# A change to a kernel

A Trainium2 kernel in raw Bass. Each change is traced through the code before it is run; then its result is given, and at the end why.

## The inputs

The reference program's inputs, by name, type and shape:

~~~text
x: float32 [128, 64, 128]
ctx_1024: float32 [128, 64, 128]
L0_xattn_Wq: float32 [128, 128]
L0_xattn_bq: float32 [128]
L0_xattn_Wk: float32 [128, 128]
L0_xattn_bk: float32 [128]
L0_xattn_Wv: float32 [128, 128]
L0_xattn_bv: float32 [128]
L0_xattn_Wo: float32 [128, 128]
L0_xattn_bo: float32 [128]
L0_ffn_weight: float32 [128, 128]
L0_ffn_bias: float32 [128]
L0_ffn_so_conv_w: float32 [32, 4]
L0_ffn_so_conv_b: float32 [32]
L0_ffn_so_gamma: float32 [32]
L0_ffn_so_beta: float32 [32]
L0_ffn_so_lin_w: float32 [128, 32]
L0_ffn_so_lin_b: float32 [128]
L0_ffn_si_conv_w: float32 [32, 4]
L0_ffn_si_conv_b: float32 [32]
L0_ffn_si_gamma: float32 [32]
L0_ffn_si_beta: float32 [32]
L0_ffn_si_lin_w: float32 [128, 32]
L0_ffn_si_lin_b: float32 [128]
~~~

## The kernel

This version passes the check below. Parts that the changes do not touch are left out, as marked.

~~~python
from contextlib import ExitStack
import numpy as np
import concourse.bass as bass
from concourse import mybir
F32 = mybir.dt.float32
BF16 = mybir.dt.bfloat16
ALU = mybir.AluOpType
ACT = mybir.ActivationFunctionType
AX = mybir.AxisListType
BATCH, SEQ, DIM, HEADS = 128, 64, 128, 16
DH = DIM // HEADS
PAIRS = 4
GROUPS = BATCH // (2 * PAIRS)
TILES = GROUPS * PAIRS
GTOK = PAIRS * 2 * SEQ
HALF = PAIRS * SEQ
PARTS = 3
RUNS = (3, 2, 1)
ROWS = sum(RUNS) * DH
KROWS = ROWS + 2
VW = DH + 1
GATES = DIM // 4
TOPK = 32
LN_EPS = 1e-5
BN_EPS = 1e-5
SCALE = float(1.0 / np.sqrt(DH).astype(np.float32))
PICKED = -3.0e38
PT_RING = 4
STACKS = 3
CTX_RING = 4
STACK = 16 * 2 * len(RUNS)
MAXES = 16 * 2
WRITES = 16 * 2
RESTS = 10
def spread(a, n):
    start = a * 64 + {3: 0, 2: 1, 1: 1 + 2 * 2 * DH}[n]
    return slice(start, start + 2 * (n * DH - 1) + 1, 2)
def wait(eng, sem, value):
    if value > 0:
        eng.wait_ge(sem, value)
def build(nc, x, ctxT, wq, wk, wv, wo, bqk, bv, bo, bf, ffn_w, conv, gate_cols, lin_w, ident, minus_rows, ones_row, out):
    with ExitStack() as ctx:
        def sb(name, shape, dt=F32):
            return ctx.enter_context(nc.sbuf_tensor(name, shape, dt))
        def ps(name, shape, dt=F32):
            return ctx.enter_context(nc.psum_tensor(name, shape, dt))
        def sem(name):
            return ctx.enter_context(nc.semaphore(name))
        xr = sb("xr", [128, TILES, DIM])
        x2n = [sb(f"x2n{s}", [128, PAIRS, DIM]) for s in range(2)]
        gates = sb("gates", [2 * GATES + 1, TILES * 128])
        stacks = [sb(f"stacks{s}", [128, 2, HEADS, HALF], BF16) for s in range(STACKS)]
        qst = [stacks[s][:, 0, :, :] for s in range(STACKS)]
        kst = [stacks[s][:, 1, :, :] for s in range(STACKS)]
# ... lines 55 to 57 left out
        q32 = sb("q32", [128, GTOK])
        k32 = sb("k32", [128, GTOK])
        q_rest = sb("q_rest", [128, GTOK])
        k_rest = sb("k_rest", [128, GTOK])
        q_parts = sb("q_parts", [128, PARTS, GTOK], BF16)
        k_parts = sb("k_parts", [128, PARTS, GTOK], BF16)
# ... lines 64 to 71 left out
        mT = sb("mT", [64, 2, 128], BF16)
        st1 = sb("st1", [128, PAIRS, 6])
        st2 = sb("st2", [128, PAIRS, 6])
        ag1 = sb("ag1", [128, PAIRS, 2])
        ag2 = sb("ag2", [128, PAIRS, 2])
        ve1 = sb("ve1", [128, PAIRS])
        ve2 = sb("ve2", [128, PAIRS])
        rs1 = sb("rs1", [128, PAIRS])
        rs2 = sb("rs2", [128, TILES])
        nm1 = sb("nm1", [128, PAIRS])
        nm2 = sb("nm2", [128, TILES])
        gate_st = sb("gate_st", [2 * GATES, GROUPS, 6])
# ... lines 84 to 106 left out
            gated_x.append(room[:, 2048:2560].rearrange("p (t c) -> p t c", t=PAIRS))
            full_s.append(room[:, 2560:3072].rearrange("p (t c) -> p t c", t=PAIRS))
            y_sb.append(room[:, 3072:3584].rearrange("p (t c) -> p t c", t=PAIRS))
        scratch = [nc.dram_tensor(f"scratch{s}", (2, 8, 128, HALF), BF16).ap() for s in range(2)]
        xsT = q32
        yin = k32[:, :].rearrange("q (p c) -> q p c", p=PAIRS)
        top_first = [sb(f"top_first{s}", [128, 2 * PAIRS, 8]) for s in range(2)]
# ... lines 114 to 123 left out
        ps_logits = [[b[:, :, :].rearrange("q h t -> q (h t)").rearrange("q (t c) -> q t c", t=2) for b in banks] for banks in (ps_row, ps_col)]
        pv_flat = ps_pv[:, 0:HEADS * 2 * VW]
        pv_view = pv_flat.rearrange("q (h a v) -> q h a v", a=2, v=VW)
        id_in, qk_in, rest_in, rows_in = sem("id_in"), sem("qk_in"), sem("rest_in"), sem("rows_in")
        x_in = [sem(f"x_in{s}") for s in range(4)]
        ctx_in = [sem(f"ctx_in{s}") for s in range(CTX_RING)]
        moved = [sem(f"moved{s}") for s in range(STACKS)]
        q_out = [sem(f"q_out{s}") for s in range(2)]
        k_out = [sem(f"k_out{s}") for s in range(2)]
        m_moved = [[sem(f"m_moved{h}{s}") for s in range(STACKS)] for h in range(2)]
        pe_xT, pe_q, pe_k, pe_v = sem("pe_xT"), sem("pe_q"), sem("pe_k"), sem("pe_v")
        pe_row, pe_col, pe_pv = sem("pe_row"), sem("pe_col"), sem("pe_pv")
# ... lines 136 to 139 left out
        act_ln2, act_x2T, act_conv, act_gelu = (sem(f"act_{n}") for n in ("ln2", "x2T", "conv", "gelu"))
        dve_st1, dve_ag1, dve_st2, dve_ag2 = (sem(f"dve_{n}") for n in ("st1", "ag1", "st2", "ag2"))
        dve_max, dve_mhi, dve_m = sem("dve_max"), sem("dve_mhi"), sem("dve_m")
        dve_den, dve_attn, dve_x1, dve_gate = (sem(f"dve_{n}") for n in ("den", "attn", "x1", "gate"))
        dve_split, dve_bias = sem("dve_split"), sem("dve_bias")
        gp_qsplit = sem("gp_qsplit")
        dve_half, dve_idb, dve_frame = sem("dve_half"), sem("dve_idb"), sem("dve_frame")
        dve_ksplit, dve_ab = sem("dve_ksplit"), sem("dve_ab")
        dve_ve1, dve_nm1, dve_ve2, dve_nm2 = (sem(f"dve_{n}") for n in ("ve1", "nm1", "ve2", "nm2"))
        gp_rs1, gp_rs2, gp_split, gp_xb, gp_bn = (sem(f"gp_{n}") for n in ("rs1", "rs2", "split", "xb", "bn"))
        p2_x2T, p2_lin, p2_full, p2_xsT, p2_yin = (sem(f"p2_{n}") for n in ("x2T", "lin", "full", "xsT", "yin"))
# ... lines 151 to 156 left out
        FIRST, LAST = -3, GROUPS + 2
        def there(g):
            return 0 <= g < GROUPS
        def tile(tensor, g):
            return tensor[:, PAIRS * g:PAIRS * (g + 1), :]
        def upto(n):
            return min(n, GROUPS)
        def slot(g):
            return g % STACKS
        def uses(g):
            return g // STACKS + 1
        block = ctx.enter_context(nc.Block())
        @block.sync
        def _(sp):
            def load_x(g):
                if g >= 4:
                    wait(sp, dve_ag1, g - 3)
                sp.dma_start(tile(xr, g), tile(x, g)).then_inc(x_in[g % 4], 16)
            def load_ctx(g):
                wait(sp, pe_v, g - CTX_RING + 1)
                sp.dma_start(cT[g % CTX_RING][:, :, :, :], ctxT[:, g]).then_inc(ctx_in[g % CTX_RING], 16)
            load_x(0)
            load_ctx(0)
            sp.dma_start(idf[:, :], ident).then_inc(id_in, 16)
            for g in (1, 2):
                load_x(g)
                load_ctx(g)
            for dst, src in ((wv_sb, wv), (wo_sb, wo), (bv_wide, bv), (bo_row, bo), (conv_sb, conv), (gcol, gate_cols),
                             (wf_sb, ffn_w), (lin_sb, lin_w), (bf_row, bf)):
                sp.dma_start(dst[:, :], src).then_inc(rest_in, 16)
            sp.dma_start(gates[2 * GATES:2 * GATES + 1, :], ones_row).then_inc(rest_in, 16)
            for a in range(2):
                for s in range(STACKS):
                    sp.dma_start(kst[s][a * 64 + ROWS:a * 64 + KROWS, :, :].rearrange("r h t -> r (h t)"), minus_rows).then_inc(rows_in, 16)
            def write_parts(g, parts, first, done):
                s = g % 2
                if parts is k_parts:
                    wait(sp, dve_ksplit, 4)
                    wait(sp, gp_split, 4 * g)
                else:
                    wait(sp, dve_split, 4 * min(g + 1, 2))
                    wait(sp, gp_qsplit, 4 * (g - 1))
                if g >= 2:
                    wait(sp, moved[slot(g - 2)], STACK * uses(g - 2))
                for a in range(2):
                    sp.dma_start(scratch[s][a, first:first + PARTS].rearrange("n c t -> c n t"),
                                 parts[:, :, a * HALF:(a + 1) * HALF]).then_inc(done[s], 16)
            def stack(g):
                s, d = g % 2, slot(g)
                wait(sp, k_out[s], WRITES * (g // 2 + 1))
                wait(sp, q_out[s], WRITES * (g // 2 + 1))
                wait(sp, pe_col, 8 * (g - STACKS + 1))
                for n in RUNS:
                    for a in range(2):
                        if n == 1:
                            src = scratch[s][a, 0:2 * PARTS:2 * PARTS - 1]
                            src = src.rearrange("k (i h) t -> i k (h t)", h=HEADS)
                        else:
                            step = 2 * PARTS - n
                            src = scratch[s][a, 0:2 * step].rearrange("(k n) (i h) t -> k n i h t", k=2, h=HEADS)[:, 0:n]
                            src = src.rearrange("k n i h t -> (n i) k (h t)")
                        sp.dma_start(stacks[d][spread(a, n), :, :, :].rearrange("r k h t -> r k (h t)"), src).then_inc(moved[d], 16)
            def maxima(g, hp):
                wait(sp, act_mT, 2 * g + hp + 1)
                wait(sp, pe_col, 8 * (g - STACKS + 1))
                for a in range(2):
                    rows = slice(a * 64 + ROWS, a * 64 + KROWS)
                    sp.dma_start(qst[slot(g)][rows, :, hp * 128:(hp + 1) * 128],
                                 mT[a * 2 * HEADS:(a + 1) * 2 * HEADS, hp, :]).then_inc(m_moved[hp][slot(g)], 16)
            for t in range(FIRST, LAST + 1):
                if 3 <= t + 3 < GROUPS:
                    load_ctx(t + 3)
# ... lines 229 to 239 left out
            for g in range(GROUPS):
                if g < GROUPS - 1:
                    wait(sp, g2_sum, 4 * g + 4)
                else:
                    sp.wait_ge(d2_out, 4)
                sp.dma_start(tile(out, g), y_sb[g % 2][:, :, :]).then_inc(out_done[g % 2], 16)
            for s in range(2):
                sp.wait_ge(out_done[s], 16 * GROUPS // 2)
        @block.tensor
        def _(pe):
            def key_side(g, hp, j):
                s = slot(g)
                if j == 0:
                    wait(pe, m_moved[hp][s], MAXES * uses(g))
                if g < STACKS and hp == 0 and j == 0:
                    pe.wait_ge(rows_in, 16 * 2 * STACKS)
                wait(pe, act_exp, 8 * g + 4 * hp + 2 * j)
                for hh in range(HEADS // 2):
                    h = j * (HEADS // 2) + hh
                    for pp, a in ((0, 0), (1, 1), (1, 0), (0, 1)):
                        rows = slice(a * 64, a * 64 + KROWS)
                        cols = slice((2 * hp + pp) * SEQ, (2 * hp + pp + 1) * SEQ)
                        mm = pe.matmul(ps_col[a][pp * SEQ:(pp + 1) * SEQ, hh, :], kst[s][rows, h, cols], qst[s][rows, h, cols],
                                       start=True, stop=True)
                        if hh == HEADS // 2 - 1 and pp != a:
                            mm.then_inc(pe_col, 1)
            def values(g, hp, j):
                s = g % 2
# ... lines 268 to 278 left out
            def turn_attn(g, hp):
                wait(pe, dve_attn, 2 * g + hp + 1)
                wait(pe, dve_x1, 2 * g + hp)
                for a in range(2):
                    mm = pe.transpose(ps_mix[:, a * 128:(a + 1) * 128], attn[:, hp, a, :], idf[:, :])
                mm.then_inc(pe_attnT, 1)
            def out_proj(g, hp):
                wait(pe, act_attnT, 2 * g + hp + 1)
                for pp in range(2):
                    mm = pe.matmul(ps_mix[:, pp * DIM:(pp + 1) * DIM], attnT[:, hp, pp, :], wo_sb[:, :],
                                   start=True, stop=True)
                mm.then_inc(pe_out, 1)
            def query_side(g, hp, j):
                s = slot(g)
                if hp == 0 and j == 0:
                    wait(pe, moved[s], STACK * uses(g))
                wait(pe, dve_max, 8 * g + 4 * hp + 2 * j)
                for hh in range(HEADS // 2):
                    h = j * (HEADS // 2) + hh
                    for pp, a in ((0, 0), (1, 1), (1, 0), (0, 1)):
                        rows = slice(a * 64, a * 64 + ROWS)
                        cols = slice((2 * hp + pp) * SEQ, (2 * hp + pp + 1) * SEQ)
                        mm = pe.matmul(ps_row[a][pp * SEQ:(pp + 1) * SEQ, hh, :], qst[s][rows, h, cols], kst[s][rows, h, cols],
                                       start=True, stop=True)
                        if hh == HEADS // 2 - 1 and pp != a:
                            mm.then_inc(pe_row, 1)
            def turn_max(g, hp):
                wait(pe, dve_m, 2 * g + hp + 1)
                if hp == 0:
                    wait(pe, act_x2T, g - 2)
                else:
                    wait(pe, act_xT, upto(g + 4))
                pe.transpose(ps_turn[0:64, 0:64].bitcast(BF16), m_parts[:, hp, :, :, :].rearrange("q a x h -> q (a x h)"),
                             idb[:, :]).then_inc(pe_mT, 1)
            def keys(g):
                wait(pe, ctx_in[g % CTX_RING], 16 * (g // CTX_RING + 1))
                wait(pe, act_q, g)
                wait(pe, act_v, g - 2)
                wait(pe, act_conv, g - 5)
                pe.matmul(ps_proj[:, :], wk_sb[:, :], cT[g % CTX_RING][:, :, :, :].rearrange("c a p m -> c (a p m)"),
                          start=True, stop=True).then_inc(pe_k, 1)
            def queries(g):
                wait(pe, act_xT, g + 1)
                wait(pe, act_k, g + 1)
                pe.matmul(ps_proj[:, :], wq_sb[:, :], xnT[:, :, :, :].rearrange("c a p s -> c (a p s)"),
                          start=True, stop=True).then_inc(pe_q, 1)
            def values_in(g):
                wait(pe, act_q, upto(g + 3))
                for x in range(PAIRS):
                    a, hp = x // 2, x % 2
                    mm = pe.matmul(ps_proj[:, x * DIM:(x + 1) * DIM],
                                   cT[g % CTX_RING][:, a, 2 * hp:2 * hp + 2, :].rearrange("c p m -> c (p m)"), wv_sb[:, :],
                                   start=True, stop=True)
                mm.then_inc(pe_v, 1)
            def turn_x2(g):
                wait(pe, act_ln2, g + 1)
                wait(pe, act_mT, min(2 * g + 6, 2 * GROUPS))
                for p in range(PAIRS):
                    mm = pe.transpose(ps_turn[:, p * 128:(p + 1) * 128], x2n[g % 2][:, p, :], idf[:, :])
                mm.then_inc(pe_x2T, 1)
            def convolve(g):
                wait(pe, act_x2T, g + 1)
                wait(pe, act_v, upto(g + 4))
                wait(pe, act_conv, g)
                pe.matmul(ps_proj[0:2 * GATES, :], conv_sb[:, :], x2T[:, :], start=True, stop=True).then_inc(pe_conv, 1)
            def turn_x(g):
                wait(pe, act_ln1, g + 1)
                wait(pe, act_xT, g)
                wait(pe, act_mT, 2 * (g - 3) + 1)
                for p in range(PAIRS):
                    mm = pe.transpose(ps_turn[:, p * 128:(p + 1) * 128], xn[g % 2][:, p, :], idf[:, :])
                mm.then_inc(pe_xT, 1)
# ... lines 351 to 469 left out
        def _(act):
            def exp_half(g, b):
                wait(act, pe_col, 8 * g + b + 1)
                wait(act, pe_pv, 4 * g + (b - PT_RING) // 2 + 1)
                act.activation(pT[:, b % PT_RING, :, :], ps_col[b % 2][:, :, :], ACT.Exp, scale=SCALE).then_inc(act_exp, 1)
            def norm(g, dst, rs, nm, first):
                for p in range(PAIRS):
                    n = first + p
                    ins = act.activation(dst[:, p, :], xr[:, PAIRS * g + p, :], ACT.Identity, bias=nm[:, n:n + 1], scale=rs[:, n:n + 1])
                return ins
            def keys_out(g):
                wait(act, pe_k, g + 1)
                wait(act, dve_ksplit, 4 * min(g, 1))
                wait(act, gp_split, 4 * (g - 1))
                act.activation(k32[:, :], ps_proj[:, :], ACT.Identity, bias=bqk_sb[:, 1:2]).then_inc(act_k, 1)
            def queries_out(g):
                wait(act, pe_q, g + 1)
                wait(act, dve_split, 4 * min(g, 2))
                wait(act, gp_qsplit, 4 * (g - 2))
                act.activation(q32[:, :], ps_proj[:, :], ACT.Identity, bias=bqk_sb[:, 0:1]).then_inc(act_q, 1)
            def values_out(g):
                s = g % 2
                wait(act, pe_v, g + 1)
                wait(act, pe_pv, 4 * (g - 1))
                if g == 0:
                    act.wait_ge(dve_frame, 4)
                for half in range(2):
                    rows = slice(half * SEQ, (half + 1) * SEQ)
                    ins = act.activation(vx[s][rows, :, :, half * VW:half * VW + DH],
                                         ps_proj[rows, :].rearrange("k (p h i) -> k p h i", p=PAIRS, i=DH), ACT.Copy)
                ins.then_inc(act_v, 1)
            def max_out(g, hp):
                wait(act, pe_mT, 2 * g + hp + 1)
                if g >= 1:
                    wait(act, m_moved[hp][slot(g - 1)], MAXES * uses(g - 1))
                act.activation(mT[:, hp, :], ps_turn[0:64, 0:64].bitcast(BF16), ACT.Copy).then_inc(act_mT, 1)
            def attn_out(g, hp):
                wait(act, pe_attnT, 2 * g + hp + 1)
                act.activation(attnT[:, hp, :, :].rearrange("d p m -> d (p m)"), ps_mix[:, 0:256], ACT.Copy).then_inc(act_attnT, 1)
            for dst, src in ((wk_sb, wk), (bqk_sb, bqk), (wq_sb, wq)):
                act.dma_start(dst[:, :], src).then_inc(qk_in, 16)
            act.wait_ge(dve_half, 2)
            act.activation(nothing[:, 1:2], nothing[:, 0:1], ACT.Identity)
            act.wait_ge(qk_in, 48)
            keys_out(0)
            for t in range(FIRST, LAST + 1):
# ... lines 516 to 567 left out
            def again(g):
                wait(act, pe_x2T, GROUPS)
                wait(act, p2_x2T, g - 1)
                wait(act, g2_xs, g - 1)
                norm(g, x2n[g % 2], rs2, nm2, PAIRS * g).then_inc(a2_x2, 1)
# ... lines 573 to 584 left out
                    def left(p, gate):
                        part = picked[s][:, p, gate * DIM:(gate + 1) * DIM]
                        n = 2 * p + gate
                        return act.activation(part, part, ACT.Exp, bias=neg_max[s][:, n:n + 1])
# ... lines 589 to 647 left out
        def _(dve):
            def stats(g, st, ag, st_sem, ag_sem, used, used_count):
                wait(dve, ag_sem, g)
                for p in range(PAIRS):
                    ins = dve.bn_stats(st[:, p, :], xr[:, PAIRS * g + p, :])
                ins.then_inc(st_sem, 1)
                wait(dve, used, used_count)
                wait(dve, st_sem, g + 1)
                for p in range(PAIRS):
                    ins = dve.bn_aggr(ag[:, p, :], st[:, p, :])
                ins.then_inc(ag_sem, 1)
            def row_max(g, b):
                wait(dve, pe_row, 8 * g + b + 1)
                hp, j, a = b // 4, (b // 2) % 2, b % 2
                if b % 4 == 0:
                    wait(dve, dve_m, 2 * (g - 1) + hp + 1)
                dve.tensor_reduce(m32[:, hp, a, j * (HEADS // 2):(j + 1) * (HEADS // 2)], ps_row[a][:, :, :],
                                  AX.X, ALU.max).then_inc(dve_max, 1)
            def max_parts(g, hp):
                wait(dve, dve_max, 8 * g + 4 * hp + 4)
                wait(dve, pe_mT, 2 * (g - 1) + hp + 1)
                dve.tensor_copy(m_parts[:, hp, :, 0, :], m32[:, hp, :, :]).then_inc(dve_mhi, 1)
                wait(dve, dve_mhi, 2 * g + hp + 1)
                dve.tensor_tensor(m_parts[:, hp, :, 1, :], m32[:, hp, :, :], m_parts[:, hp, :, 0, :],
                                  ALU.subtract).then_inc(dve_m, 1)
            def normalise(g, hp):
                wait(dve, pe_pv, 4 * g + 2 * hp + 2)
                wait(dve, dve_attn, 2 * (g - 1) + hp + 1)
                dve.reciprocal(den[:, hp, :, :], pv_view[:, :, :, DH]).then_inc(dve_den, 1)
                wait(dve, pe_attnT, 2 * (g - 1) + hp + 1)
                wait(dve, dve_den, 2 * g + hp + 1)
                for a in range(2):
                    ins = dve.tensor_tensor(attn[:, hp, a, :].rearrange("q (h i) -> q h i", i=DH), pv_view[:, :, a, 0:DH],
                                            den[:, hp, :, a].unsqueeze(2).broadcast_to([128, HEADS, DH]), ALU.mult)
                ins.then_inc(dve_attn, 1)
            def residual(g, hp):
                wait(dve, pe_out, 2 * g + hp + 1)
                wait(dve, gp_xb, g + 1)
                part = xr[:, PAIRS * g + 2 * hp:PAIRS * g + 2 * hp + 2, :]
                dve.tensor_tensor(part, part, ps_mix[:, 0:2 * DIM].rearrange("q (p c) -> q p c", p=2), ALU.add).then_inc(dve_x1, 1)
            def split_queries(g):
                wait(dve, act_q, g + 1)
                if g >= 1:
                    wait(dve, q_out[(g - 1) % 2], WRITES * ((g - 1) // 2 + 1))
                wait(dve, dve_split, 4 * g)
                dve.tensor_copy(q_parts[:, 0, :], q32[:, :]).then_inc(dve_split, 1)
                wait(dve, dve_split, 4 * g + 1)
                dve.tensor_tensor(q_rest[:, :], q32[:, :], q_parts[:, 0, :], ALU.subtract).then_inc(dve_split, 1)
                wait(dve, dve_split, 4 * g + 2)
                dve.tensor_copy(q_parts[:, 1, :], q_rest[:, :]).then_inc(dve_split, 1)
                wait(dve, dve_split, 4 * g + 3)
                dve.tensor_tensor(q_parts[:, 2, :], q_rest[:, :], q_parts[:, 1, :], ALU.subtract).then_inc(dve_split, 1)
            def split_first_keys():
                dve.wait_ge(act_k, 1)
                dve.tensor_copy(k_parts[:, 2, :], k32[:, :]).then_inc(dve_ksplit, 1)
                dve.wait_ge(dve_ksplit, 1)
                dve.tensor_tensor(k_rest[:, :], k32[:, :], k_parts[:, 2, :], ALU.subtract).then_inc(dve_ksplit, 1)
                dve.wait_ge(dve_ksplit, 2)
                dve.tensor_copy(k_parts[:, 1, :], k_rest[:, :]).then_inc(dve_ksplit, 1)
                dve.wait_ge(dve_ksplit, 3)
                dve.tensor_tensor(k_parts[:, 0, :], k_rest[:, :], k_parts[:, 1, :], ALU.subtract).then_inc(dve_ksplit, 1)
            def urgent_rstd(g, ag, ve, rs, nm, ready, added, powered, done):
                wait(dve, ready, g + 1)
                dve.tensor_scalar(ve[:, :], ag[:, :, 1], LN_EPS, None, ALU.add).then_inc(added, 1)
                wait(dve, powered, 4 * g + 4)
                dve.scalar_tensor_tensor(nm, ag[:, :, 0], -1.0, rs, ALU.mult, ALU.mult).then_inc(done, 1)
            def first_stats(g):
                if there(g):
                    wait(dve, x_in[g % 4], 16 * (g // 4 + 1))
                    stats(g, st1, ag1, dve_st1, dve_ag1, gp_rs1, 4 * g)
            dve.memset(half_neg[:, :], -0.5).then_inc(dve_half, 1)
            dve.memset(nothing[:, :], 0.0).then_inc(dve_half, 1)
            for t in range(FIRST - 1, LAST + 2):
                if there(t - 1):
                    row_max(t - 1, 6)
                    row_max(t - 1, 7)
                    max_parts(t - 1, 1)
                if t == 0:
                    dve.tensor_copy(idb[:, :], idf[:, :]).then_inc(dve_idb, 1)
                    dve.wait_ge(pe_bias, 1)
                    dve.wait_ge(rest_in, 16 * RESTS)
                    dve.tensor_tensor(bo_row[:, :], bo_row[:, :], ps_mix[:, 0:DIM], ALU.add).then_inc(dve_bias, 1)
                if there(t - 2):
                    residual(t - 2, 0)
                if there(t - 4):
                    g = t - 4
                    wait(dve, act_conv, g + 1)
                    dve.bn_stats(gate_st[:, g, :], gates[0:2 * GATES, g * GTOK:(g + 1) * GTOK]).then_inc(dve_gate, 1)
                if there(t - 2):
                    normalise(t - 2, 1)
                if there(t):
                    row_max(t, 0)
                    row_max(t, 1)
                if t == FIRST + 1:
                    split_first_keys()
                if t < 0:
                    if there(t + 2) and t >= FIRST:
                        split_queries(t + 2)
                else:
                    first_stats(t + 4)
                if t == FIRST + 1:
                    for s in range(2):
                        dve.memset(vx[s][:, :, :, :].rearrange("k p h v -> k (p h v)"), 0.0).then_inc(dve_frame, 1)
                    dve.wait_ge(dve_frame, 2)
                    for s in range(2):
                        for a in range(2):
                            ins = dve.memset(vx[s][a * SEQ:(a + 1) * SEQ, :, :, a * VW + DH], 1.0)
                        ins.then_inc(dve_frame, 1)
                if there(t):
                    row_max(t, 2)
                    row_max(t, 3)
                    max_parts(t, 0)
                if there(t - 2):
                    residual(t - 2, 1)
                    wait(dve, dve_x1, 2 * (t - 2) + 2)
                    stats(t - 2, st2, ag2, dve_st2, dve_ag2, gp_rs2, 4 * (t - 2))
                    if t - 2 == GROUPS - 1:
                        last = slice(TILES - PAIRS, TILES)
                        urgent_rstd(GROUPS - 1, ag2, ve2, rs2[:, last], nm2[:, last], dve_ag2, dve_ve2, gp_rs2, dve_nm2)
                if there(t - 1):
                    normalise(t - 1, 0)
                if there(t):
                    row_max(t, 4)
                    row_max(t, 5)
                if t < 0:
                    first_stats(t + 4)
                    if t + 4 == 0:
                        urgent_rstd(0, ag1, ve1, rs1[:, :], nm1[:, :], dve_ag1, dve_ve1, gp_rs1, dve_nm1)
                        dve.wait_ge(dve_nm1, 1)
            dve.wait_ge(dve_gate, GROUPS)
            dve.bn_aggr(gate_ag[:, :], gate_st[:, :, :].rearrange("c g n -> c (g n)")).then_inc(dve_gate, 1)
            dve.wait_ge(dve_gate, GROUPS + 1)
            dve.tensor_scalar(gate_ab[:, 0:1], gate_ag[:, 1:2], BN_EPS, None, ALU.add).then_inc(dve_ab, 1)
            dve.wait_ge(gp_bn, 1)
# ... lines 782 to 784 left out
            dve.wait_ge(dve_ab, 3)
            dve.tensor_tensor(gate_ab[:, 3:4], gcol[:, 2:3], gate_ab[:, 0:1], ALU.subtract).then_inc(dve_ab, 1)
            def chain(n):
                return n // 2, slice((n % 2) * DIM, (n % 2 + 1) * DIM)
# ... lines 789 to 840 left out
        def _(pool):
# ... lines 842 to 857 left out
            def add_bias(g):
                if g == 0:
                    pool.wait_ge(dve_bias, 1)
                wait(pool, act_ln1, g + 1)
                pool.tensor_tensor(tile(xr, g), tile(xr, g), bo_row[:, :].unsqueeze(1).broadcast_to([128, PAIRS, DIM]),
                                   ALU.add).then_inc(gp_xb, 1)
            def split_keys(g):
                wait(pool, act_k, g + 1)
                if g >= 1:
                    wait(pool, k_out[(g - 1) % 2], WRITES * ((g - 1) // 2 + 1))
                wait(pool, gp_split, 4 * (g - 1))
                pool.tensor_copy(k_parts[:, 2, :], k32[:, :]).then_inc(gp_split, 1)
                wait(pool, gp_split, 4 * (g - 1) + 1)
                pool.tensor_tensor(k_rest[:, :], k32[:, :], k_parts[:, 2, :], ALU.subtract).then_inc(gp_split, 1)
                wait(pool, gp_split, 4 * (g - 1) + 2)
                pool.tensor_copy(k_parts[:, 1, :], k_rest[:, :]).then_inc(gp_split, 1)
                wait(pool, gp_split, 4 * (g - 1) + 3)
                pool.tensor_tensor(k_parts[:, 0, :], k_rest[:, :], k_parts[:, 1, :], ALU.subtract).then_inc(gp_split, 1)
            def split_queries(g):
                wait(pool, act_q, g + 1)
                wait(pool, q_out[(g - 1) % 2], WRITES * ((g - 1) // 2 + 1))
                wait(pool, gp_qsplit, 4 * (g - 2))
                pool.tensor_copy(q_parts[:, 0, :], q32[:, :]).then_inc(gp_qsplit, 1)
                wait(pool, gp_qsplit, 4 * (g - 2) + 1)
                pool.tensor_tensor(q_rest[:, :], q32[:, :], q_parts[:, 0, :], ALU.subtract).then_inc(gp_qsplit, 1)
                wait(pool, gp_qsplit, 4 * (g - 2) + 2)
                pool.tensor_copy(q_parts[:, 1, :], q_rest[:, :]).then_inc(gp_qsplit, 1)
                wait(pool, gp_qsplit, 4 * (g - 2) + 3)
                pool.tensor_tensor(q_parts[:, 2, :], q_rest[:, :], q_parts[:, 1, :], ALU.subtract).then_inc(gp_qsplit, 1)
            pool.wait_ge(dve_half, 1)
            for t in range(FIRST, LAST + 1):
                if there(t + 3):
# ... lines 890 to 901 left out
            pool.wait_ge(dve_ab, 1)
            pool.tensor_tensor(gate_ab[:, 1:2], gate_ab[:, 0:1], half_neg[0:2 * GATES, 0:1], ALU.pow).then_inc(gp_bn, 1)
            for t in range(0, GROUPS + 1):
                if there(t):
# ... lines 906 to 934 left out
                    wait(pool, a2_yin, g + 1)
                    pool.tensor_tensor(y_sb[s][:, :, :], y_sb[s][:, :, :], yin[:, :, :], ALU.add).then_inc(g2_sum, 1)
_INPUTS = ("x", "ctxT", "wq", "wk", "wv", "wo", "bqk", "bv", "bo", "bf", "ffn_w", "conv", "gate_cols", "lin_w",
           "ident", "minus_rows", "ones_row")
def layouts(inp):
    f = np.float32
    p = {n.replace("L0_", ""): np.asarray(v) for n, v in inp.items()}
    def by_group(a):
        return a.reshape(GROUPS, 2, PAIRS, SEQ, DIM)
    order = np.arange(DIM).reshape(HEADS, DH).T.reshape(-1)
    conv = np.zeros((DIM, 2 * GATES), f)
    lin = np.zeros((2 * GATES + 1, 2 * DIM), f)
    for n, side in enumerate(("so", "si")):
        for g in range(GATES):
            conv[4 * g:4 * g + 4, n * GATES + g] = p[f"ffn_{side}_conv_w"][g]
        lin[n * GATES:(n + 1) * GATES, n * DIM:(n + 1) * DIM] = p[f"ffn_{side}_lin_w"].T
        lin[2 * GATES, n * DIM:(n + 1) * DIM] = p[f"ffn_{side}_lin_b"]
    return {
        "x": by_group(p["x"]).transpose(1, 3, 0, 2, 4).reshape(128, TILES, DIM),
        "ctxT": by_group(p["ctx_1024"]).transpose(4, 0, 1, 2, 3),
        "wq": p["xattn_Wq"].T[:, order], "wk": p["xattn_Wk"].T[:, order],
        "wv": p["xattn_Wv"].T, "wo": p["xattn_Wo"].T,
        "bqk": np.stack([p["xattn_bq"][order], p["xattn_bk"][order]], 1),
        "bv": np.repeat(p["xattn_bv"][:, None], 128, 1),
        "bo": np.repeat(p["xattn_bo"][None], 128, 0), "bf": np.repeat(p["ffn_bias"][None], 128, 0),
        "ffn_w": p["ffn_weight"], "conv": conv,
        "gate_cols": np.stack([np.concatenate([p[f"ffn_so_{n}"], p[f"ffn_si_{n}"]]) for n in ("conv_b", "gamma", "beta")], 1),
        "lin_w": lin, "ident": np.eye(128, dtype=f),
        "minus_rows": np.full((2, HEADS * HALF), -1.0, mybir.dt.np(BF16)), "ones_row": np.ones((1, TILES * 128), f),
    }
def kernel(**inputs):
    import concourse.bacc as bacc
    from concourse.bass_utils import run_bass_kernel_spmd
    nc = bacc.Bacc("TRN2", target_bir_lowering=False, num_devices=1)
    arrays, args = {}, []
    for name, a in layouts(inputs).items():
        a = np.ascontiguousarray(a)
        arrays[f"in_{name}_dram"] = a
        args.append(nc.dram_tensor(f"in_{name}_dram", a.shape, mybir.dt.from_np(a.dtype), kind="ExternalInput").ap())
    args.append(nc.dram_tensor("out_dram", (128, TILES, DIM), F32, kind="ExternalOutput").ap())
    build(nc, *args)
    got = run_bass_kernel_spmd(nc, [arrays], core_ids=[0]).results[0]["out_dram"]
    return got.reshape(2, SEQ, GROUPS, PAIRS, DIM).transpose(2, 0, 3, 1, 4).reshape(BATCH, SEQ, DIM)
~~~

## The check

Each version is built for the chip and then run in the instruction-level simulator with its race detector on. The run must end, and the outputs must be finite and agree with the reference within bounds. A version can fail by a data race, a semaphore race, a deadlock, NaN or inf, wrong values, a read of memory that it has not written, or a refusal by the build. The simulator fills memory that was never written with NaN and refuses most reads of bytes that still belong to an earlier tile.

## Change 1, to the kernel above

~~~diff
--- before.py
+++ after.py
@@ -15,9 +15,9 @@
 GTOK = PAIRS * 2 * SEQ
 HALF = PAIRS * SEQ
 PARTS = 3
-RUNS = (3, 2, 1)
-ROWS = sum(RUNS) * DH
-KROWS = ROWS + 2
+MID, HIGH, LOW = 0, 1, 2
+RUNS = ((MID, MID), (HIGH, MID), (MID, HIGH))
+MAX_ROWS = slice(3, 128, 32)
 VW = DH + 1
 GATES = DIM // 4
 TOPK = 32
@@ -28,17 +28,13 @@
 PT_RING = 4
 STACKS = 3
 CTX_RING = 4
-STACK = 16 * 2 * len(RUNS)
-MAXES = 16 * 2
+STACK = 16 * (2 * len(RUNS) + 1)
 WRITES = 16 * 2
 RESTS = 10
-def spread(a, n):
-    start = a * 64 + {3: 0, 2: 1, 1: 1 + 2 * 2 * DH}[n]
-    return slice(start, start + 2 * (n * DH - 1) + 1, 2)
 def wait(eng, sem, value):
     if value > 0:
         eng.wait_ge(sem, value)
-def build(nc, x, ctxT, wq, wk, wv, wo, bqk, bv, bo, bf, ffn_w, conv, gate_cols, lin_w, ident, minus_rows, ones_row, out):
+def build(nc, x, ctxT, wq, wk, wv, wo, bqk, bv, bo, bf, ffn_w, conv, gate_cols, lin_w, ident, fixed_rows, ones_row, out):
     with ExitStack() as ctx:
         def sb(name, shape, dt=F32):
             return ctx.enter_context(nc.sbuf_tensor(name, shape, dt))
@@ -107,7 +103,7 @@
             gated_x.append(room[:, 2048:2560].rearrange("p (t c) -> p t c", t=PAIRS))
             full_s.append(room[:, 2560:3072].rearrange("p (t c) -> p t c", t=PAIRS))
             y_sb.append(room[:, 3072:3584].rearrange("p (t c) -> p t c", t=PAIRS))
-        scratch = [nc.dram_tensor(f"scratch{s}", (2, 8, 128, HALF), BF16).ap() for s in range(2)]
+        scratch = [nc.dram_tensor(f"scratch{s}", (2, 2 * PARTS, 128, HALF), BF16).ap() for s in range(2)]
         xsT = q32
         yin = k32[:, :].rearrange("q (p c) -> q p c", p=PAIRS)
         top_first = [sb(f"top_first{s}", [128, 2 * PAIRS, 8]) for s in range(2)]
@@ -124,7 +120,8 @@
         ps_logits = [[b[:, :, :].rearrange("q h t -> q (h t)").rearrange("q (t c) -> q t c", t=2) for b in banks] for banks in (ps_row, ps_col)]
         pv_flat = ps_pv[:, 0:HEADS * 2 * VW]
         pv_view = pv_flat.rearrange("q (h a v) -> q h a v", a=2, v=VW)
-        id_in, qk_in, rest_in, rows_in = sem("id_in"), sem("qk_in"), sem("rest_in"), sem("rows_in")
+        id_in, qk_in, rest_in = sem("id_in"), sem("qk_in"), sem("rest_in")
+        rows_in = [sem(f"rows_in{s}") for s in range(STACKS)]
         x_in = [sem(f"x_in{s}") for s in range(4)]
         ctx_in = [sem(f"ctx_in{s}") for s in range(CTX_RING)]
         moved = [sem(f"moved{s}") for s in range(STACKS)]
@@ -144,6 +141,7 @@
         dve_split, dve_bias = sem("dve_split"), sem("dve_bias")
         gp_qsplit = sem("gp_qsplit")
         dve_half, dve_idb, dve_frame = sem("dve_half"), sem("dve_idb"), sem("dve_frame")
+        dve_zero, gp_zero = sem("dve_zero"), sem("gp_zero")
         dve_ksplit, dve_ab = sem("dve_ksplit"), sem("dve_ab")
         dve_ve1, dve_nm1, dve_ve2, dve_nm2 = (sem(f"dve_{n}") for n in ("ve1", "nm1", "ve2", "nm2"))
         gp_rs1, gp_rs2, gp_split, gp_xb, gp_bn = (sem(f"gp_{n}") for n in ("rs1", "rs2", "split", "xb", "bn"))
@@ -185,9 +183,6 @@
                              (wf_sb, ffn_w), (lin_sb, lin_w), (bf_row, bf)):
                 sp.dma_start(dst[:, :], src).then_inc(rest_in, 16)
             sp.dma_start(gates[2 * GATES:2 * GATES + 1, :], ones_row).then_inc(rest_in, 16)
-            for a in range(2):
-                for s in range(STACKS):
-                    sp.dma_start(kst[s][a * 64 + ROWS:a * 64 + KROWS, :, :].rearrange("r h t -> r (h t)"), minus_rows).then_inc(rows_in, 16)
             def write_parts(g, parts, first, done):
                 s = g % 2
                 if parts is k_parts:
@@ -201,28 +196,27 @@
                 for a in range(2):
                     sp.dma_start(scratch[s][a, first:first + PARTS].rearrange("n c t -> c n t"),
                                  parts[:, :, a * HALF:(a + 1) * HALF]).then_inc(done[s], 16)
+            def two_parts(g, first):
+                return scratch[g % 2][:, first:first + 2].rearrange("a n (i h) t -> a (n i) (h t)", h=HEADS)
             def stack(g):
                 s, d = g % 2, slot(g)
+                if g < STACKS:
+                    wait(sp, gp_zero if g == 1 else dve_zero, 1 + g // 2)
+                    sp.dma_start(kst[d][MAX_ROWS, :, :].rearrange("r h t -> r (h t)"), fixed_rows[0:4]).then_inc(rows_in[d], 16)
                 wait(sp, k_out[s], WRITES * (g // 2 + 1))
                 wait(sp, q_out[s], WRITES * (g // 2 + 1))
                 wait(sp, pe_col, 8 * (g - STACKS + 1))
-                for n in RUNS:
-                    for a in range(2):
-                        if n == 1:
-                            src = scratch[s][a, 0:2 * PARTS:2 * PARTS - 1]
-                            src = src.rearrange("k (i h) t -> i k (h t)", h=HEADS)
-                        else:
-                            step = 2 * PARTS - n
-                            src = scratch[s][a, 0:2 * step].rearrange("(k n) (i h) t -> k n i h t", k=2, h=HEADS)[:, 0:n]
-                            src = src.rearrange("k n i h t -> (n i) k (h t)")
-                        sp.dma_start(stacks[d][spread(a, n), :, :, :].rearrange("r k h t -> r k (h t)"), src).then_inc(moved[d], 16)
+                sp.dma_start(qst[d][MAX_ROWS, :, :].rearrange("r h t -> r (h t)"), fixed_rows[4:8]).then_inc(moved[d], 16)
+                for run, (q_first, k_first) in enumerate(RUNS):
+                    rows = slice(run, 128, 4)
+                    sp.dma_start(kst[d][rows, :, :].rearrange("r h t -> r (h t)"),
+                                 two_parts(g, PARTS + k_first)).then_inc(moved[d], 16)
+                    sp.dma_start(qst[d][rows, :, :].rearrange("r h t -> r (h t)"),
+                                 two_parts(g, q_first)).then_inc(moved[d], 16)
             def maxima(g, hp):
                 wait(sp, act_mT, 2 * g + hp + 1)
-                wait(sp, pe_col, 8 * (g - STACKS + 1))
-                for a in range(2):
-                    rows = slice(a * 64 + ROWS, a * 64 + KROWS)
-                    sp.dma_start(qst[slot(g)][rows, :, hp * 128:(hp + 1) * 128],
-                                 mT[a * 2 * HEADS:(a + 1) * 2 * HEADS, hp, :]).then_inc(m_moved[hp][slot(g)], 16)
+                wait(sp, moved[slot(g)], STACK * uses(g))
+                sp.dma_start(qst[slot(g)][MAX_ROWS, :, hp * 128:(hp + 1) * 128], mT[:, hp, :]).then_inc(m_moved[hp][slot(g)], 16)
             for t in range(FIRST, LAST + 1):
                 if 3 <= t + 3 < GROUPS:
                     load_ctx(t + 3)
@@ -250,14 +244,12 @@
             def key_side(g, hp, j):
                 s = slot(g)
                 if j == 0:
-                    wait(pe, m_moved[hp][s], MAXES * uses(g))
-                if g < STACKS and hp == 0 and j == 0:
-                    pe.wait_ge(rows_in, 16 * 2 * STACKS)
+                    wait(pe, m_moved[hp][s], 16 * uses(g))
                 wait(pe, act_exp, 8 * g + 4 * hp + 2 * j)
                 for hh in range(HEADS // 2):
                     h = j * (HEADS // 2) + hh
                     for pp, a in ((0, 0), (1, 1), (1, 0), (0, 1)):
-                        rows = slice(a * 64, a * 64 + KROWS)
+                        rows = slice(a * 64, a * 64 + 64)
                         cols = slice((2 * hp + pp) * SEQ, (2 * hp + pp + 1) * SEQ)
                         mm = pe.matmul(ps_col[a][pp * SEQ:(pp + 1) * SEQ, hh, :], kst[s][rows, h, cols], qst[s][rows, h, cols],
                                        start=True, stop=True)
@@ -292,11 +284,13 @@
                 s = slot(g)
                 if hp == 0 and j == 0:
                     wait(pe, moved[s], STACK * uses(g))
+                    if g < STACKS:
+                        pe.wait_ge(rows_in[s], 16)
                 wait(pe, dve_max, 8 * g + 4 * hp + 2 * j)
                 for hh in range(HEADS // 2):
                     h = j * (HEADS // 2) + hh
                     for pp, a in ((0, 0), (1, 1), (1, 0), (0, 1)):
-                        rows = slice(a * 64, a * 64 + ROWS)
+                        rows = slice(a * 64, a * 64 + 64)
                         cols = slice((2 * hp + pp) * SEQ, (2 * hp + pp + 1) * SEQ)
                         mm = pe.matmul(ps_row[a][pp * SEQ:(pp + 1) * SEQ, hh, :], qst[s][rows, h, cols], kst[s][rows, h, cols],
                                        start=True, stop=True)
@@ -501,7 +495,7 @@
             def max_out(g, hp):
                 wait(act, pe_mT, 2 * g + hp + 1)
                 if g >= 1:
-                    wait(act, m_moved[hp][slot(g - 1)], MAXES * uses(g - 1))
+                    wait(act, m_moved[hp][slot(g - 1)], 16 * uses(g - 1))
                 act.activation(mT[:, hp, :], ps_turn[0:64, 0:64].bitcast(BF16), ACT.Copy).then_inc(act_mT, 1)
             def attn_out(g, hp):
                 wait(act, pe_attnT, 2 * g + hp + 1)
@@ -690,22 +684,22 @@
                 if g >= 1:
                     wait(dve, q_out[(g - 1) % 2], WRITES * ((g - 1) // 2 + 1))
                 wait(dve, dve_split, 4 * g)
-                dve.tensor_copy(q_parts[:, 0, :], q32[:, :]).then_inc(dve_split, 1)
+                dve.tensor_copy(q_parts[:, HIGH, :], q32[:, :]).then_inc(dve_split, 1)
                 wait(dve, dve_split, 4 * g + 1)
-                dve.tensor_tensor(q_rest[:, :], q32[:, :], q_parts[:, 0, :], ALU.subtract).then_inc(dve_split, 1)
+                dve.tensor_tensor(q_rest[:, :], q32[:, :], q_parts[:, HIGH, :], ALU.subtract).then_inc(dve_split, 1)
                 wait(dve, dve_split, 4 * g + 2)
-                dve.tensor_copy(q_parts[:, 1, :], q_rest[:, :]).then_inc(dve_split, 1)
+                dve.tensor_copy(q_parts[:, MID, :], q_rest[:, :]).then_inc(dve_split, 1)
                 wait(dve, dve_split, 4 * g + 3)
-                dve.tensor_tensor(q_parts[:, 2, :], q_rest[:, :], q_parts[:, 1, :], ALU.subtract).then_inc(dve_split, 1)
+                dve.tensor_tensor(q_parts[:, LOW, :], q_rest[:, :], q_parts[:, MID, :], ALU.subtract).then_inc(dve_split, 1)
             def split_first_keys():
                 dve.wait_ge(act_k, 1)
-                dve.tensor_copy(k_parts[:, 2, :], k32[:, :]).then_inc(dve_ksplit, 1)
+                dve.tensor_copy(k_parts[:, HIGH, :], k32[:, :]).then_inc(dve_ksplit, 1)
                 dve.wait_ge(dve_ksplit, 1)
-                dve.tensor_tensor(k_rest[:, :], k32[:, :], k_parts[:, 2, :], ALU.subtract).then_inc(dve_ksplit, 1)
+                dve.tensor_tensor(k_rest[:, :], k32[:, :], k_parts[:, HIGH, :], ALU.subtract).then_inc(dve_ksplit, 1)
                 dve.wait_ge(dve_ksplit, 2)
-                dve.tensor_copy(k_parts[:, 1, :], k_rest[:, :]).then_inc(dve_ksplit, 1)
+                dve.tensor_copy(k_parts[:, MID, :], k_rest[:, :]).then_inc(dve_ksplit, 1)
                 dve.wait_ge(dve_ksplit, 3)
-                dve.tensor_tensor(k_parts[:, 0, :], k_rest[:, :], k_parts[:, 1, :], ALU.subtract).then_inc(dve_ksplit, 1)
+                dve.tensor_tensor(k_parts[:, LOW, :], k_rest[:, :], k_parts[:, MID, :], ALU.subtract).then_inc(dve_ksplit, 1)
             def urgent_rstd(g, ag, ve, rs, nm, ready, added, powered, done):
                 wait(dve, ready, g + 1)
                 dve.tensor_scalar(ve[:, :], ag[:, :, 1], LN_EPS, None, ALU.add).then_inc(added, 1)
@@ -717,6 +711,7 @@
                     stats(g, st1, ag1, dve_st1, dve_ag1, gp_rs1, 4 * g)
             dve.memset(half_neg[:, :], -0.5).then_inc(dve_half, 1)
             dve.memset(nothing[:, :], 0.0).then_inc(dve_half, 1)
+            dve.memset(stacks[0][:, :, :, :].bitcast(F32).rearrange("r k h t -> r (k h t)"), 0.0).then_inc(dve_zero, 1)
             for t in range(FIRST - 1, LAST + 2):
                 if there(t - 1):
                     row_max(t - 1, 6)
@@ -727,24 +722,16 @@
                     dve.wait_ge(pe_bias, 1)
                     dve.wait_ge(rest_in, 16 * RESTS)
                     dve.tensor_tensor(bo_row[:, :], bo_row[:, :], ps_mix[:, 0:DIM], ALU.add).then_inc(dve_bias, 1)
-                if there(t - 2):
-                    residual(t - 2, 0)
-                if there(t - 4):
-                    g = t - 4
-                    wait(dve, act_conv, g + 1)
-                    dve.bn_stats(gate_st[:, g, :], gates[0:2 * GATES, g * GTOK:(g + 1) * GTOK]).then_inc(dve_gate, 1)
-                if there(t - 2):
-                    normalise(t - 2, 1)
                 if there(t):
                     row_max(t, 0)
                     row_max(t, 1)
+                if there(t - 2):
+                    residual(t - 2, 0)
+                    normalise(t - 2, 1)
                 if t == FIRST + 1:
                     split_first_keys()
-                if t < 0:
-                    if there(t + 2) and t >= FIRST:
-                        split_queries(t + 2)
-                else:
-                    first_stats(t + 4)
+                if FIRST <= t < 0 and there(t + 2):
+                    split_queries(t + 2)
                 if t == FIRST + 1:
                     for s in range(2):
                         dve.memset(vx[s][:, :, :, :].rearrange("k p h v -> k (p h v)"), 0.0).then_inc(dve_frame, 1)
@@ -753,10 +740,22 @@
                         for a in range(2):
                             ins = dve.memset(vx[s][a * SEQ:(a + 1) * SEQ, :, :, a * VW + DH], 1.0)
                         ins.then_inc(dve_frame, 1)
+                    dve.memset(stacks[2][:, :, :, :].bitcast(F32).rearrange("r k h t -> r (k h t)"), 0.0).then_inc(dve_zero, 1)
                 if there(t):
                     row_max(t, 2)
                     row_max(t, 3)
                     max_parts(t, 0)
+                if there(t - 4):
+                    g = t - 4
+                    wait(dve, act_conv, g + 1)
+                    dve.bn_stats(gate_st[:, g, :], gates[0:2 * GATES, g * GTOK:(g + 1) * GTOK]).then_inc(dve_gate, 1)
+                first_stats(t + 4)
+                if t + 4 == 0:
+                    urgent_rstd(0, ag1, ve1, rs1[:, :], nm1[:, :], dve_ag1, dve_ve1, gp_rs1, dve_nm1)
+                    dve.wait_ge(dve_nm1, 1)
+                if there(t):
+                    row_max(t, 4)
+                    row_max(t, 5)
                 if there(t - 2):
                     residual(t - 2, 1)
                     wait(dve, dve_x1, 2 * (t - 2) + 2)
@@ -766,14 +765,6 @@
                         urgent_rstd(GROUPS - 1, ag2, ve2, rs2[:, last], nm2[:, last], dve_ag2, dve_ve2, gp_rs2, dve_nm2)
                 if there(t - 1):
                     normalise(t - 1, 0)
-                if there(t):
-                    row_max(t, 4)
-                    row_max(t, 5)
-                if t < 0:
-                    first_stats(t + 4)
-                    if t + 4 == 0:
-                        urgent_rstd(0, ag1, ve1, rs1[:, :], nm1[:, :], dve_ag1, dve_ve1, gp_rs1, dve_nm1)
-                        dve.wait_ge(dve_nm1, 1)
             dve.wait_ge(dve_gate, GROUPS)
             dve.bn_aggr(gate_ag[:, :], gate_st[:, :, :].rearrange("c g n -> c (g n)")).then_inc(dve_gate, 1)
             dve.wait_ge(dve_gate, GROUPS + 1)
@@ -866,24 +857,25 @@
                 if g >= 1:
                     wait(pool, k_out[(g - 1) % 2], WRITES * ((g - 1) // 2 + 1))
                 wait(pool, gp_split, 4 * (g - 1))
-                pool.tensor_copy(k_parts[:, 2, :], k32[:, :]).then_inc(gp_split, 1)
+                pool.tensor_copy(k_parts[:, HIGH, :], k32[:, :]).then_inc(gp_split, 1)
                 wait(pool, gp_split, 4 * (g - 1) + 1)
-                pool.tensor_tensor(k_rest[:, :], k32[:, :], k_parts[:, 2, :], ALU.subtract).then_inc(gp_split, 1)
+                pool.tensor_tensor(k_rest[:, :], k32[:, :], k_parts[:, HIGH, :], ALU.subtract).then_inc(gp_split, 1)
                 wait(pool, gp_split, 4 * (g - 1) + 2)
-                pool.tensor_copy(k_parts[:, 1, :], k_rest[:, :]).then_inc(gp_split, 1)
+                pool.tensor_copy(k_parts[:, MID, :], k_rest[:, :]).then_inc(gp_split, 1)
                 wait(pool, gp_split, 4 * (g - 1) + 3)
-                pool.tensor_tensor(k_parts[:, 0, :], k_rest[:, :], k_parts[:, 1, :], ALU.subtract).then_inc(gp_split, 1)
+                pool.tensor_tensor(k_parts[:, LOW, :], k_rest[:, :], k_parts[:, MID, :], ALU.subtract).then_inc(gp_split, 1)
             def split_queries(g):
                 wait(pool, act_q, g + 1)
                 wait(pool, q_out[(g - 1) % 2], WRITES * ((g - 1) // 2 + 1))
                 wait(pool, gp_qsplit, 4 * (g - 2))
-                pool.tensor_copy(q_parts[:, 0, :], q32[:, :]).then_inc(gp_qsplit, 1)
+                pool.tensor_copy(q_parts[:, HIGH, :], q32[:, :]).then_inc(gp_qsplit, 1)
                 wait(pool, gp_qsplit, 4 * (g - 2) + 1)
-                pool.tensor_tensor(q_rest[:, :], q32[:, :], q_parts[:, 0, :], ALU.subtract).then_inc(gp_qsplit, 1)
+                pool.tensor_tensor(q_rest[:, :], q32[:, :], q_parts[:, HIGH, :], ALU.subtract).then_inc(gp_qsplit, 1)
                 wait(pool, gp_qsplit, 4 * (g - 2) + 2)
-                pool.tensor_copy(q_parts[:, 1, :], q_rest[:, :]).then_inc(gp_qsplit, 1)
+                pool.tensor_copy(q_parts[:, MID, :], q_rest[:, :]).then_inc(gp_qsplit, 1)
                 wait(pool, gp_qsplit, 4 * (g - 2) + 3)
-                pool.tensor_tensor(q_parts[:, 2, :], q_rest[:, :], q_parts[:, 1, :], ALU.subtract).then_inc(gp_qsplit, 1)
+                pool.tensor_tensor(q_parts[:, LOW, :], q_rest[:, :], q_parts[:, MID, :], ALU.subtract).then_inc(gp_qsplit, 1)
+            pool.memset(stacks[1][:, :, :, :].bitcast(F32).rearrange("r k h t -> r (k h t)"), 0.0).then_inc(gp_zero, 1)
             pool.wait_ge(dve_half, 1)
             for t in range(FIRST, LAST + 1):
                 if there(t + 3):
@@ -935,7 +927,7 @@
                     wait(pool, a2_yin, g + 1)
                     pool.tensor_tensor(y_sb[s][:, :, :], y_sb[s][:, :, :], yin[:, :, :], ALU.add).then_inc(g2_sum, 1)
 _INPUTS = ("x", "ctxT", "wq", "wk", "wv", "wo", "bqk", "bv", "bo", "bf", "ffn_w", "conv", "gate_cols", "lin_w",
-           "ident", "minus_rows", "ones_row")
+           "ident", "fixed_rows", "ones_row")
 def layouts(inp):
     f = np.float32
     p = {n.replace("L0_", ""): np.asarray(v) for n, v in inp.items()}
@@ -960,7 +952,7 @@
         "ffn_w": p["ffn_weight"], "conv": conv,
         "gate_cols": np.stack([np.concatenate([p[f"ffn_so_{n}"], p[f"ffn_si_{n}"]]) for n in ("conv_b", "gamma", "beta")], 1),
         "lin_w": lin, "ident": np.eye(128, dtype=f),
-        "minus_rows": np.full((2, HEADS * HALF), -1.0, mybir.dt.np(BF16)), "ones_row": np.ones((1, TILES * 128), f),
+        "fixed_rows": np.repeat(np.array([-1.0, 0.0], mybir.dt.np(BF16)), 4 * HEADS * HALF).reshape(8, -1), "ones_row": np.ones((1, TILES * 128), f),
     }
 def kernel(**inputs):
     import concourse.bacc as bacc
~~~

### Trace

1. The diff in order.
 - Constants: `MID, HIGH, LOW = 0, 1, 2`, pair-valued `RUNS`, `MAX_ROWS = slice(3, 128, 32)`, `STACK = 16 * 7`; `ROWS`, `KROWS`, `MAXES` and `spread` go.
 - `scratch` shrinks from 8 to 6 parts; `rows_in` becomes three semaphores; `dve_zero` and `gp_zero` are new.
 - SP: minus-row loads move into `stack`, which has seven DMAs on `moved`; `maxima` becomes one DMA, waiting on `moved` instead of `pe_col`.
 - PE: 64 rows on both sides; `rows_in[s]` is waited in `query_side`.
 - ACT: `max_out` counts 16 per use.
 - DVE: part indices, memsets of `stacks[0]` and `stacks[2]`, reordered main loop.
 - Pool: part indices, memset of `stacks[1]`.
 - Host: `fixed_rows`.

2. Are the products of parts the same set? The old source for n=3 put query parts 0,1,2 against scratch 3,4,5. With k stored low, mid, high, that is HL, MM, LH (query letter first). n=2 gave scratch 0,1 against 4,5: HM, MH. n=1 gave 0 against 5: HH. The new (0,0) gives MM, HH; (1,0) gives query HIGH, LOW against key MID, HIGH: HM, LH; (0,1) gives MH, HL. Six products, the same six. All four splitting routines (DVE queries, DVE first keys, Pool keys, Pool queries) store the rounded value at HIGH, the second at MID, the last at LOW. The old reads fix keys at scratch 3 to 5, and `PARTS + k_first` reaches at most 3+1+1 = 5, inside six parts.

3. Row placement. `slice(run, 128, 4)` has 32 rows. `two_parts` has shape [2, 16, 4096]: a, then (n i) with i=8, n stride 128·256 = 8·(16·256), so the merge is regular. Row index a·16 + n·8 + i lands at partition run + 4·that; a=0 fills 0..63 and a=1 fills 64..127. Destination is [32, 4096], the same 131072 elements in the same order. Does the DMA accept unequal ranks? The old `maxima` sent [32,128] into [2,16,128] and passed, so ranks may differ. The strided slice must round its count up: the old `spread` had length 2k-1 with step 2 for k rows, so it does; 125/32 gives 4 and 126/4 gives 32. The partition step stays in dim 0 of the destination, as the Trainium skill's DMA page requires.

4. Max rows. Partitions 3, 35, 67, 99: two per half, all 3 mod 4, disjoint from runs 0, 1, 2. `mT` rows are ordered (a x h), 64 = 4·16, so row 3 gets a0 high, 35 a0 rest, 67 a1 high, 99 a1 rest. `fixed_rows` has 2·16384 values in 8 rows of 4096: rows 0:4 are -1, rows 4:8 are 0. Key side adds -1·(hi+lo), as before.

5. Unwritten rows: who fills 7, 11, 15 and so on, now that PE reads 64 rows? The memsets cover both k and q of each slot. The fp32 view is [128, 2·16·128], zero in whole words. `stack(0)` waits `dve_zero` 1, `stack(1)` waits `gp_zero` 1, `stack(2)` waits `dve_zero` 1+1 = 2. All later DMAs of that slot follow that wait on SP. Nothing printed writes the filler rows again while `query_side` and `key_side` still read them. So 0·0 stands there, not NaN.

6. Does `query_side` pick up a maximum? Each `stack(g)` rewrites q MAX_ROWS with 0. For g=3, slot 0 holds group 0's maxima; the DMA waits `pe_col` 8, all of group 0's key reads. PE then waits `moved[0]` at 112·2 = 224; seven DMAs of 16 per use give 112. The k rows need `rows_in[s]` 16, one DMA each, waited for g=0,1,2 before the first matmul; later groups keep the -1. Product is 0·(-1).

7. `maxima(g, 0)` writes columns 0:128 of rows that `query_side` now also reads. Are those reads over? `act_mT` 2g+1 follows `pe_mT`, `dve_m` 2g+1, `dve_max` 8g+4, and `row_max(g,3)` waits `pe_row` 8g+4, the last matmul of hp 0. Matmuls complete in program order per the Trainium skill's tensor page. `query_side(g,1)` reads columns 128:256, other bytes. The hp 1 write follows `pe_row` 8g+8 likewise.

8. The dropped `pe_col` wait in `maxima`: it kept group g-3's key reads apart. Now `moved[slot(g)] >= 112·uses(g)` needs `stack(g)`, whose DMAs were issued after that same `pe_col` wait. It also orders the zero-row write before the maxima write, a new write-after-write. `mT` reuse: `max_out(g,hp)` waits 16·uses(g-1), one DMA per half. For g=15, slot(14)=2, uses 5: 80. Agrees.

9. Semaphore races. `moved[d]` rises again only at `stack(g+3)`, which waits `pe_col` 8(g+1), after PE's wait for g. Because `maxima(g)` waits for the full count, no partial sum from two uses counts. `write_parts(g)` waits `moved[slot(g-2)]` before overwriting scratch, unchanged with the new STACK. `dve_zero` has one in-order producer.

10. DVE order, t=-4: memsets, `first_stats(0)`, urgent rstd. `first_stats` for t<0 keeps its place after the splits. At t=-2, the splits, vx frame and `stacks[2]` memset; none needs slot 2, so `stack(2)` has no cycle through it. At t=5: row_max(4,6..7), max_parts, row_max(5,0..1), residual(3,0), normalise(3,1), row_max(5,2..3), max_parts(5,0), gate stats 1, first_stats 9, row_max(5,4..5), residual(3,1), stats2, normalise(4,0). At t=18: only gate stats 14; t=19 does 15, so `dve_gate` still reaches 16.

11. Can that order deadlock? `row_max(t,0)` now precedes residual(t-2,0) and normalise(t-2,1). PE would have to reach `query_side(t,0,0)` before `turn_attn(t-2,1)`, which waits `dve_x1` 2(t-2)+1. Likewise `row_max(t,4)` now precedes residual(t-2,1) and normalise(t-1,0), so `query_side(t,1,0)` must precede `turn_attn(t-1,0)`. `query_side` itself waits only `moved`, `rows_in` and `dve_max`. PE's call order is in left-out lines and is not guessed; no printed wait closes a cycle.

12. Same-engine pairs: stats2 still waits `dve_x1` 2(t-2)+2; urgent rstd keeps its waits; max_parts waits `dve_max` 8g+4 after row_max 2,3. Pool's memset is SBUF only and legal. Four extra semaphores are small against the 256 on the core, of which some are reserved.

13. Weighing: layout, counts, zero filling and the new ordering all close. The riskiest access is the maxima write over zeroed rows that `query_side` reads; `wait(sp, moved[slot(g)], STACK * uses(g))` together with the `act_mT` chain closes it. The remaining risk is a deadlock from DVE's reorder against the unseen PE order. The forecast is a pass.

Verdict before the run: it passes the check (chance of passing: 77 in 100).

### Result

The version passed the check. It also gave the right result on a Trainium2 chip.

## Why change 1 passed

A near version failed with a semaphore race:

~~~text
SemaphoreRace: SP (I-100) increments semaphore 103:rows_in from 16 to 32 and is not ordered after PE (I-603)'s wait for it >= 16, which can be met by SP (I-79) (incremented it to 16) and also by this update: on hardware the wait may pass after either.
~~~

From that version to this one:

~~~diff
--- before.py
+++ after.py
@@ -121,5 +121,6 @@
         pv_flat = ps_pv[:, 0:HEADS * 2 * VW]
         pv_view = pv_flat.rearrange("q (h a v) -> q h a v", a=2, v=VW)
-        id_in, qk_in, rest_in, rows_in = sem("id_in"), sem("qk_in"), sem("rest_in"), sem("rows_in")
+        id_in, qk_in, rest_in = sem("id_in"), sem("qk_in"), sem("rest_in")
+        rows_in = [sem(f"rows_in{s}") for s in range(STACKS)]
         x_in = [sem(f"x_in{s}") for s in range(4)]
         ctx_in = [sem(f"ctx_in{s}") for s in range(CTX_RING)]
@@ -202,5 +203,5 @@
                 if g < STACKS:
                     wait(sp, gp_zero if g == 1 else dve_zero, 1 + g // 2)
-                    sp.dma_start(kst[d][MAX_ROWS, :, :].rearrange("r h t -> r (h t)"), fixed_rows[0:4]).then_inc(rows_in, 16)
+                    sp.dma_start(kst[d][MAX_ROWS, :, :].rearrange("r h t -> r (h t)"), fixed_rows[0:4]).then_inc(rows_in[d], 16)
                 wait(sp, k_out[s], WRITES * (g // 2 + 1))
                 wait(sp, q_out[s], WRITES * (g // 2 + 1))
@@ -285,5 +286,5 @@
                     wait(pe, moved[s], STACK * uses(g))
                     if g < STACKS:
-                        pe.wait_ge(rows_in, 16 * (g + 1))
+                        pe.wait_ge(rows_in[s], 16)
                 wait(pe, dve_max, 8 * g + 4 * hp + 2 * j)
                 for hh in range(HEADS // 2):
~~~

The easiest place to break was the -1 rows, now loaded one slot at a time. The wait that closed the old `rows_in` needed 96, the sum of all six loads, so nothing could add to it afterwards. Now `stack(1)` may issue its load before PE has passed its wait for group 0: `gp_zero` is unrelated to PE, and `pe_col` is not waited for while `8 * (g - STACKS + 1)` is at most 0.

The near version kept one `rows_in`, with `pe.wait_ge(rows_in, 16 * (g + 1))`. The message names SP's I-79 raising it to 16, I-100 raising it from 16 to 32, and PE's I-603 waiting for 16. Likely I-79 is the load of `stack(0)` and I-100 that of `stack(1)`.

The rule comes from the message, and from the Trainium skill's DMA page: two DMAs in flight on one semaphore can fill each other's count, and completion is not FIFO. The wait for 16 would then not by itself show that all of slot 0's key rows had landed.

This version raises `rows_in[d]` once, by 16, and PE waits `rows_in[s], 16`, so only that slot's load can meet it. `dve_zero` may count to 2 because DVE's memsets finish in order. The maxima writes are kept off earlier writes and reads by the full `moved` count and the `act_mT` chain.

The trace in hindsight. The forecast was right. Step 6 decided the place: "one DMA each, waited for g=0,1,2" is what closes it, but it was used as a count and for missing -1 rows. Step 9, on semaphore races, treats `moved` and `dve_zero` and leaves `rows_in` out, so the reason for three semaphores was not stated.

Step 11 rested on PE's call order, which is left out; the pass settles that DVE's new order does not deadlock. Step 2 leaned on the old reads for the key parts' place in `scratch`, since the calls are left out; the correct values settle that. Step 3's strided slices and unequal ranks are settled by the build and the chip run.

To carry over. When one early load is split into per-slot DMAs whose waits now take partial totals, check whether a later slot's DMA can be in flight both before the earlier wait has passed and before the loads it counts have landed. If it can, a shared counting semaphore does not show which load landed.
